# A change to a kernel

A Trainium2 kernel in raw Bass. Each change is traced through the code before it is run; then its result is given, and at the end why.

## The inputs

From the reference program:

~~~python
kernel_name = 'mk_macaron_d1_jaxref_r8_7745a9'
~~~

The reference program's inputs, by name, type and shape:

~~~text
L0_attn_x: float32 [8, 1024, 128]
L0_attn_Wq: float32 [128, 128]
L0_attn_bq: float32 [128]
L0_attn_Wk: float32 [128, 128]
L0_attn_bk: float32 [128]
L0_attn_Wv: float32 [128, 128]
L0_attn_bv: float32 [128]
L0_attn_Wo: float32 [128, 128]
L0_attn_bo: float32 [128]
L0_ffn_wqkv: float32 [2, 128, 1536]
L0_ffn_q_scale: float32 [2, 64]
L0_ffn_k_scale: float32 [2, 64]
L0_ffn_wo: float32 [2, 512, 128]
L0_ffn_ln_g: float32 [2, 128]
L0_ffn_ln_b: float32 [2, 128]
L0_ffn_w1: float32 [2, 128, 682]
L0_ffn_b1: float32 [2, 682]
L0_ffn_w2: float32 [2, 341, 128]
L0_ffn_b2: float32 [2, 128]
~~~

## The kernel

This version passes the check below. Parts that the changes do not touch are left out, as marked.

~~~python
from contextlib import ExitStack
import numpy as np
import concourse.bass as bass
from concourse import mybir
F32 = mybir.dt.float32
BF16 = mybir.dt.bfloat16
ACT = mybir.ActivationFunctionType
ALU = mybir.AluOpType
AX_X = mybir.AxisListType.X
P = 128
HEADS, DH, WIN = 8, 64, 64
INNER = HEADS * DH
HALF = P // 2
DEPTH = 2
LAYERS = 2 * DEPTH
HID = int(P * 4 * 2 / 3)
HID_CHUNKS = [(c, min(P, HID - c)) for c in range(0, HID, P)]
GROUP = 4
# ... lines 19 to 25 stand in the diff
def rotary_tables(n):
    half = np.arange(0, DH, 2, dtype=np.float32)
    inv_freq = (1.0 / (10000.0 ** (half / DH).astype(np.float64))).astype(np.float32)
    t = np.arange(n, dtype=np.float32)
    freqs = (t[:, None] * inv_freq[None, :]).astype(np.float64)
    base = ((half + 0.4 * DH) / (1.4 * DH)).astype(np.float32)
# ... lines 32 to 38 stand in the diff
    return out.astype(np.float32)
def window_masks():
    i = np.arange(P)[:, None] % WIN
# ... lines 42 to 47 left out
        self.L, self.row, self.n, self.m = L, row, n, m
class Group:
    def __init__(self, L, row, n, pairs, i):
        self.L, self.row, self.n, self.pairs, self.i = L, row, n, pairs, i
# ... lines 52 to 54 left out
def wait(engine, semaphore, value):
    if value > 0:
        engine.wait_ge(semaphore, value)
def before(t, k, times=1):
    return times * (t.n + 1 - k)
def macaron(nc, x_in, wq_in, bq_in, wk_in, bk_in, wv_in, bv_in, wo_att_in, bo_in,
            wqkv_in, qs_in, ks_in, wo_in, lng_in, lnb_in, w1_in, b1_in, w2_in, b2_in,
            rot_in, mask_in, id_in, out):
    B, N, D = x_in.shape
    MT = N // P
    NT = B * MT
    NG = NT // GROUP
# ... lines 67 to 71 left out
    with ExitStack() as ctx:
        sb = lambda n, s, dt=F32: ctx.enter_context(nc.sbuf_tensor(n, s, dt))
        sem = lambda n: ctx.enter_context(nc.semaphore(n))
        X = sb("X", [P, NT, D])
        Y = sb("Y", [P, NT, D])
        ident = sb("ident", [P, P])
        neg_half = sb("neg_half", [P, 16])
        ones_row = sb("ones_row", [1, P])
        psum = ctx.enter_context(nc.psum_tensor("psum", [P, 8 * BANK], F32))
        def bank(i, lo=0, hi=BANK, rows=slice(0, P)):
            return psum[rows, i * BANK + lo:i * BANK + hi]
        wqkv = sb("wqkv", [P, 3 * INNER])
        wo = sb("wo", [P, INNER // P, P])
# ... lines 85 to 95 left out
        mask = sb("mask", [P, 2, BANK], BF16)
        ident16 = sb("ident16", [P, P], BF16)
        windows16 = sb("windows16", [P, P], BF16)
# ... lines 99 to 114 stand in the diff
            sb(n, [P, MT]) for n in ("half_even", "half_diff", "half_diff_sq", "spread", "spread_eps"))
        mean, var_eps, rstd = (sb(n, [P, 2, MT]) for n in ("mean", "var_eps", "rstd"))
        hid2 = sb("hid2", [P, 2, GCOLS])
# ... lines 118 to 120 left out
        shared = sb("shared", [P, 10 * N])
        h = shared[:, 0:3 * N].rearrange("p (i m d) -> p i m d", i=3, m=MT)
# ... lines 123 to 135 stand in the diff
        xT = qk_cos[:]
# ... lines 137 to 155 left out
        (ident_in, consts_in, consts_done, wa_in, w1_in_sem, w2_in_sem, scales_in, b1_psum, tables_ready,
# ... lines 157 to 170 stand in the diff
         vo_ready, shift_ready, ones_done, g_scores, th_half_ready, th_full_ready, mix_ready, theta_ready,
         top_ready, bias_ready, g_probs_ready, pT_psum, pT_ready, out_psum, g_rsum_ready, g_o, x_ready) = map(
# ... lines 173 to 176 left out
        vprev_ready = [sem(f"vprev_ready{i}") for i in range(4)]
        h_in = [sem(f"h_in{i}") for i in range(3)]
        heads = lambda t: t.rearrange("p (h d) -> p h d", d=DH)
        def tile_at(L, row):
            return Tile(L, row, L * NT + row, row % MT) if 0 <= row < NT else None
        def group_at(L, row):
            return Group(L, row, L * NG + row, L * NP + row // 2, row % 2) if 0 <= row < NG else None
# ... lines 184 to 187 left out
        def fills(L, g):
            return over(L) and g - NG >= -4
# ... lines 190 to 212 left out
        def pair(L, g, c):
            k = 3 * (g - two_pairs_from(L)) + c
# ... lines 215 to 228 stand in the diff
                return None
# ... lines 230 to 234 left out
        def _(sp):
# ... lines 236 to 277 left out
            def load_global():
                sp.wait_ge(pv_ready, NT * DEPTH)
                for i, t in enumerate((wq_in, wk_in, wv_in, wo_att_in)):
                    sp.dma_start(w_att[:, i, :], t).then_inc(w_in, 16)
                for i, t in enumerate((bq_in, bk_in, bv_in)):
                    sp.dma_start(bias[:, i:i + 1], t.rearrange("(p o) -> p o", o=1)).then_inc(w_in, 16)
                sp.dma_start(bo, bo_in.rearrange("(o p) -> o p", o=1)).then_inc(w_in, 16)
            def store(b):
# ... lines 286 to 292 stand in the diff
                    sp.dma_start(vprev[0:WIN, t.m % 4], lo).then_inc(vprev_ready[t.m % 4], 16)
# ... lines 294 to 319 left out
            sp.dma_start(mask32, mask_in.rearrange("t p c -> p t c")).then_inc(consts_in, 16)
# ... lines 321 to 327 stand in the diff
        @block.gpsimd
# ... lines 329 to 340 stand in the diff
                wait(pool, z_ready, 2 * GROUP * (pairs - 1))
                nc.gpsimd.tensor_tensor(rstd[:, pairs % 2, :], var_eps[:, pairs % 2, :], neg_half[:, 0:MT],
                                        ALU.pow).then_inc(rstd_ready, 1)
            def normalise(T, rows):
# ... lines 345 to 350 left out
                nc.gpsimd.tensor_tensor(ln_rstd[:, q:q + n], ln_rstd[:, q:q + n], neg_half[:, 0:n],
                                        ALU.pow).then_inc(ln_root, 1)
                pool.wait_ge(ln_root, len(units))
                for i, row in enumerate(rows):
                    nc.gpsimd.tensor_scalar(Y[:, row, :], X[:, row, :], ln_moments[:, q + i, 0:1],
# ... lines 356 to 364 stand in the diff
                    deviation(L, 0)
                if s == NT - 1:
                    deviation(L, 1)
            def halves(L, g):
# ... lines 369 to 388 left out
        @block.scalar
# ... lines 390 to 406 stand in the diff
                x = x_bank(t)
                nc.scalar.copy(hT[0:HALF, t.m * P:(t.m + 1) * P], bank(x, 0, P, slice(0, HALF))).then_inc(hT_ready, 1)
# ... lines 409 to 415 stand in the diff
                wait(act, v_psum, before(t, 0))
# ... lines 417 to 423 stand in the diff
                    act.wait_ge(probsT_psum, 2 * t.n + i + 1)
                    wait(act, pv_ready, before(t, 1))
                    nc.scalar.copy(probsT[:, cols], bank(6 + i)).then_inc(probsT_ready, 1)
            def rotated(t):
                wait(act, scores_ready, before(t, 2))
                if t.row == 0 and t.L == DEPTH:
                    act.wait_ge(out_psum, NT)
                act.wait_ge(qkT_psum, 2 * t.n + 1)
                src = bank(0).rearrange("p (c n) -> p c n", n=P)
                nc.scalar.copy(kT[:, (t.m + 1) % 4, :, 0:WIN], src[:, :, WIN:P]).then_inc(kT_ready, 1)
                nc.scalar.copy(kT[:, t.m % 4, :, WIN:KT], src).then_inc(kT_ready, 1)
                act.wait_ge(qkT_psum, 2 * t.n + 2)
                nc.scalar.copy(qT[:, t.m % 2].rearrange("p c n -> p (c n)"), bank(qT_bank(t))).then_inc(qT_ready, 1)
            def normal(t):
                act.wait_ge(zT_psum, t.n + 1)
                wait(act, ag_psum, 3 * t.n)
                nc.scalar.copy(zT, bank(7 if t.row else 0)).then_inc(zT_ready, 1)
            def gated(t, c):
                size = HID_CHUNKS[c][1]
                act.wait_ge(ag_psum, 3 * t.n + c + 1)
                wait(act, hid_ready, 3 * t.n + c - 2)
                if c == 0:
                    act.wait_ge(b1_ready, 2 * t.L + 2)
# ... lines 447 to 478 stand in the diff
                gated(t, 0)
                if new:
                    tokens(new)
# ... lines 482 to 484 left out
                gated(t, 2)
                if new:
                    squares(new, 1)
# ... lines 488 to 494 stand in the diff
                for kind, i in first_pieces(L, g):
# ... lines 496 to 511 left out
            def global_slot(k):
                if t := query_at(k - 1):
# ... lines 514 to 519 left out
                    nc.scalar.activation(g_probs[:, q, :], theta[:, q, :], ACT.Exp, bias=bias_top[:, q:q + 1],
                                         scale=0.1).then_inc(g_probs_ready, 1)
# ... lines 522 to 547 left out
        def _(dve):
# ... lines 549 to 565 left out
            def gate_biases(L):
# ... lines 567 to 570 left out
                last = HID_CHUNKS[-1][1]
# ... lines 572 to 586 left out
            def maxima(t):
                for i in range(2):
                    s = bank(3 + i).rearrange("p (h k) -> p h k", k=P)
                    wait(dve, scores_ready, before(t, 0))
                    wait(dve, probs_ready, before(t, 1, 2))
# ... lines 592 to 620 stand in the diff
                    dve.wait_ge(tables_ready, 4 * t.L + 4)
                    if t.L == DEPTH:
                        dve.wait_ge(g_scores, NT)
                sin_part(t, 0)
                cos_part(t, 0)
            def keys(t):
                dve.wait_ge(sq_ready, 2 * t.n + 2)
                cos_part(t, 1)
                wait(dve, floor_ready, before(t, 1))
                nc.vector.tensor_reduce(ssq[:], sq[:].rearrange("p (h d) -> p h d", d=DH), AX_X,
# ... lines 631 to 638 stand in the diff
            def statistics(L, p):
                pairs = L * NP + p
                hp, q = h[:, pairs % 3], pairs % 2
                dve.wait_ge(h_in[pairs % 3], 48 * (pairs // 3 + 1))
                for m in range(MT):
                    nc.vector.bn_stats(stats[:, m, :], hp[:, m, :]).then_inc(stats_ready, 1)
                dve.wait_ge(stats_ready, MT * (pairs + 1))
# ... lines 646 to 666 left out
            def product(t, c):
                size = HID_CHUNKS[c][1]
                dve.wait_ge(gate_ready, 3 * t.n + c + 1)
                wait(dve, mlp_ready, t.n - 1)
                nc.vector.scalar_tensor_tensor(
                    out=hid[c][0:size, t.i, :], in0=bank(pair(t.L, t.row, c)[0][0], rows=slice(0, size)),
                    scalar=b1g[0:size, 0, c:c + 1], in1=gate[c][0:size, :],
                    op0=ALU.add, op1=ALU.mult).then_inc(hid_ready, 1)
# ... lines 675 to 691 left out
            def residual(t):
                dve.wait_ge(mlp_ready, t.n + 1)
                y = Y[:, t.row * GROUP:(t.row + 1) * GROUP, :].rearrange("p m d -> p (m d)")
                nc.vector.tensor_tensor(y, bank(6), y, ALU.add).then_inc(y_ready, 1)
                if t.L % DEPTH == DEPTH - 1:
                    half_done(t)
            def local_slot(L, s):
# ... lines 699 to 720 stand in the diff
                    keys(t)
# ... lines 722 to 734 left out
                if s == NT - 2:
                    centre(group_at(L, 1))
                if s == NT - 1:
# ... lines 738 to 745 stand in the diff
                if u := group_at(L, g + 1):
                    centre(u)
                if u := group_at(L, g - 2):
# ... lines 749 to 842 left out
            nc.vector.memset(neg_half[:], -0.5).then_inc(consts_done, 1)
            nc.vector.memset(ones_row[:], 1.0).then_inc(consts_done, 1)
# ... lines 845 to 851 stand in the diff
            dve.wait_ge(ident_in, 16)
            nc.vector.tensor_copy(ident16[:], ident[:]).then_inc(consts_done, 1)
# ... lines 854 to 860 left out
            residual(group_at(LAYERS - 1, NG - 2))
            residual(group_at(LAYERS - 1, NG - 1))
        @block.tensor
        def _(pe):
            def gate_offsets(L):
                pe.wait_ge(w1_in_sem, 16 * 9 * (L + 1))
                wait(pe, zT_ready, NG * L)
                if L == DEPTH:
                    pe.wait_ge(vo_ready, 3 * B)
                for half in range(2):
                    for c, (lo, size) in enumerate(HID_CHUNKS):
                        col = half * 3 + c
                        last = nc.tensor.matmul(bank(7, col, col + 1, slice(0, size)),
# ... lines 874 to 907 stand in the diff
                    last = nc.tensor.transpose(bank(7 if t.row else 0, k * P, (k + 1) * P), z[:, t.i, k, :], ident[:])
                last.then_inc(zT_psum, 1)
            def combine(t):
                if t.row == 0:
                    pe.wait_ge(w2_in_sem, 16 * 4 * (t.L + 1))
                pe.wait_ge(hid_ready, 3 * t.n + 3)
                if t.row:
                    pe.wait_ge(y_ready, t.n)
                for k in range(GROUP):
                    for c, (lo, size) in enumerate(HID_CHUNKS):
                        rows = size if c < NC - 1 else size + 1
                        last = nc.tensor.matmul(bank(6, k * P, (k + 1) * P),
                                                hid[c][0:rows, t.i, k * P:(k + 1) * P], w2[0:rows, c, :],
                                                start=(c == 0), stop=(c == NC - 1))
                last.then_inc(mlp_ready, 1)
# ... lines 923 to 929 stand in the diff
                    pe.wait_ge(pT_ready, 2 * NT)
                elif t.row == 0:
                    wait(pe, hid_ready, 3 * NG * t.L)
# ... lines 933 to 941 left out
                for hh in range(4):
                    for i in range(2):
# ... lines 944 to 948 left out
                        last = nc.tensor.matmul(bank(3 + i, hh * P, (hh + 1) * P, slice(WIN, P)), q[:, WIN:P],
                                                k[:, WIN:KT], start=False, stop=True, skip_group_check=True)
                last.then_inc(scores_ready, 1)
            def tokens_transpose(t):
                if t.L % DEPTH == 0:
# ... lines 954 to 963 stand in the diff
                    wait(pe, rot_ready, before(t, 1, 6))
                elif t.L == DEPTH:
                    pe.wait_ge(theta_ready, NT - 1)
# ... lines 967 to 997 stand in the diff
                    pe.wait_ge(wa_in, 32 * (t.L + 1))
                wait(pe, hT_ready, before(t, 0, 2))
                if i == 1:
# ... lines 1001 to 1008 stand in the diff
                    wait(pe, rot_ready, before(t, 1, 6))
                nc.tensor.matmul(bank(i), hT[:, t.m * P:(t.m + 1) * P], wqkv[:, i * INNER:(i + 1) * INNER],
# ... lines 1011 to 1018 stand in the diff
                nc.tensor.matmul(bank(v_bank(t)), hT[:, t.m * P:(t.m + 1) * P], wqkv[:, 2 * INNER:3 * INNER],
# ... lines 1020 to 1061 stand in the diff
                last.then_inc(qkT_psum, 1)
# ... lines 1063 to 1072 stand in the diff
                last.then_inc(qkT_psum, 1)
            def local_slot(L, s):
                tile = lambda d: tile_at(L, s + d)
                if s < 0:
                    if t := tile(4):
# ... lines 1078 to 1135 stand in the diff
                t = group_at(L, g)
                new = tile_at(L + 1, g - NG + 4) if fills(L, g) else None
# ... lines 1138 to 1146 left out
                gates(t, 2)
                if new:
# ... lines 1149 to 1155 stand in the diff
                combine(group_at(L, g - 1))
                if fills(L, g) and (u := tile_at(L + 1, g - NG + 2)):
                    keys_transpose(u)
                    queries_transpose(u)
            def prepare(n, kind, i):
                par, b = n % 2, piece_bank(n)
                if kind == "w" and i == 0:
                    pe.wait_ge(w_in, 16 * 8)
                    pe.wait_ge(hid_ready, 3 * (NG * (DEPTH - 1) + two_pairs_from(DEPTH - 1)))
                    for j in range(3):
                        last = nc.tensor.transpose(bank(0, j * P, (j + 1) * P), w_att[:, j, :], ident[:])
# ... lines 1167 to 1271 left out
~~~

## The check

Each version is built for the chip and then run in the instruction-level simulator with its race detector on. The run must end, and the outputs must be finite and agree with the reference within bounds. A version can fail by a data race, a semaphore race, a deadlock, NaN or inf, wrong values, a read of memory that it has not written, or a refusal by the build. The simulator fills memory that was never written with NaN and refuses most reads of bytes that still belong to an earlier tile.

## Change 1, to the kernel above

~~~diff
--- before.py
+++ after.py
@@ -19,7 +19,7 @@
 GCOLS = GROUP * P
 QK_SCALE = 8.0
 MASKED = -1e30
-HD1 = DH + 1
+NORM_SCALE = 256.0
 BANK = 512
 KT = WIN + P
 VU = P + 3
@@ -32,7 +32,7 @@
     power = (t - n // 2) / float(WIN // 2)
     scale = base[None, :].astype(np.float64) ** power[:, None].astype(np.float64)
     cos, sin = np.cos(freqs), np.sin(freqs)
-    q, k = QK_SCALE * scale, 1.0 / scale
+    q, k = NORM_SCALE * QK_SCALE * scale, NORM_SCALE / scale
     pair = lambda a, b: np.concatenate([a, b], axis=-1)
     out = np.stack([pair(cos * q, cos * q), pair(cos * k, cos * k),
                     pair(-sin * q, sin * q), pair(-sin * k, sin * k)])
@@ -99,16 +99,21 @@
         hT = sb("hT", [P, MT * P + 1])
         sq = sb("sq", [P, 2 * INNER])
         ssq = sb("ssq", [P, 16])
-        ssq_floor = sb("ssq_floor", [P, 16])
-        rnorm = sb("rnorm", [P, 16])
+        ssq_floor = sb("ssq_floor", [P, 2, 16])
+        least = sb("least", [P, 16])
+        log_ssq = sb("log_ssq", [P, 16])
+        rough = sb("rough", [P, 2, 16])
+        step = sb("step", [P, 3, 16])
+        rnorm = sb("rnorm", [P, 2, 16])
         qk_cos = sb("qk_cos", [P, 2, 2 * INNER])
         qk_sin = sb("qk_sin", [P, 2, 2 * INNER])
         qkr = sb("qkr", [P, 2 * INNER])
         qT = sb("qT", [P, 2, 4, P])
         kT = sb("kT", [P, 4, 4, KT])
-        v = sb("v", [P, 4, HEADS, HD1])
-        vprev = sb("vprev", [P, 4, HEADS, HD1])
+        v = sb("v", [P, 4, HEADS, DH])
+        vprev = sb("vprev", [P, 4, HEADS, DH])
         neg_max = sb("neg_max", [P, HEADS])
+        total_probs = sb("total_probs", [P, HEADS])
         rsum = sb("rsum", [P, HEADS])
         stats = sb("stats", [P, MT, 6])
         half_even, half_diff, half_diff_sq, spread, spread_eps = (
@@ -123,13 +128,12 @@
         z = shared[:, 3 * N:4 * N].rearrange("p (i k d) -> p i k d", i=2, k=GROUP)
         zT = shared[:, 4 * N:4 * N + GCOLS]
         gate2 = shared[:, 4 * N + GCOLS:5 * N]
-        o = shared[:, 5 * N:5 * N + INNER]
         oT = shared[:, 5 * N + INNER:6 * N]
         probsT = shared[:, 6 * N:7 * N]
-        probs = shared[:, 7 * N:8 * N]
+        probs = [shared[:, 7 * N:8 * N], shared[:, 9 * N:10 * N]]
         hid01 = shared[:, 8 * N:10 * N].rearrange("p (i c n) -> p i c n", i=2, c=2)
-        mask32 = probs.rearrange("p (t c) -> p t c", t=2)
-        gate = [probs[:, 0:GCOLS], probs[:, GCOLS:2 * GCOLS], gate2]
+        mask32 = probs[0].rearrange("p (t c) -> p t c", t=2)
+        gate = [probs[0][:, 0:GCOLS], probs[0][:, GCOLS:2 * GCOLS], gate2]
         hid = [hid01[:, :, 0, :], hid01[:, :, 1, :], hid2[:]]
         two = lambda lo: shared[:, lo * N:(lo + 2) * N].rearrange("p (i n) -> p i n", i=2)
         th_half, th_full, theta, g_probs, g_probsT = (two(2 * i) for i in range(5))
@@ -157,14 +161,14 @@
          w1g_ready, b1_ready, staged_T, hT_ready, qk_psum, v_psum, sq_ready, v_ready, ssq_ready, floor_ready,
          rnorm_ready, rot_ready, sum_ready, qkr_ready, qkT_psum, qT_ready, kT_ready,
          scores_ready, max_ready, probs_ready, probsT_psum, probsT_ready,
-         pv_ready, rsum_ready, o_ready, oT_psum, oT_ready, attn_ready, x1_ready,
+         pv_ready, total_ready, rsum_ready, share_ready, log_ready, rough_ready, step_ready, oT_ready, attn_ready, x1_ready,
          stats_ready, var_ready, eps_ready, rstd_ready, z_ready, zT_psum, zT_ready, ag_psum,
          gate_ready, hid_ready, mlp_ready, y_ready, half_ready, zero_row,
          ln_stat, ln_var, ln_eps, ln_root, ln_ready, stored) = map(sem, """ident_in consts_in consts_done wa_in
          w1_in_sem w2_in_sem scales_in b1_psum tables_ready w1g_ready b1_ready staged_T hT_ready qk_psum v_psum
          sq_ready v_ready ssq_ready floor_ready rnorm_ready rot_ready sum_ready qkr_ready
          qkT_psum qT_ready kT_ready scores_ready max_ready probs_ready probsT_psum probsT_ready
-         pv_ready rsum_ready o_ready oT_psum oT_ready attn_ready x1_ready stats_ready
+         pv_ready total_ready rsum_ready share_ready log_ready rough_ready step_ready oT_ready attn_ready x1_ready stats_ready
          var_ready eps_ready rstd_ready z_ready zT_psum zT_ready ag_psum gate_ready hid_ready
          mlp_ready y_ready half_ready zero_row ln_stat ln_var ln_eps ln_root ln_ready stored""".split())
         (w_in, wt_psum, wt_ready, fold_psum, fold_ready, xT_psum, xT_ready, proj_psum, proj_ready, vo_psum,
@@ -215,14 +219,16 @@
             if k >= 0:
                 return ((2, 3), (4, 5))[k % 2], 3 if k < 2 else 2
             if g == 0:
-                return ((0, 1), (4, 6), (0, 1))[c], None
+                return ((0, 1), (4, 3), (0, 1))[c], None
             return ((2, 3), (4, 5), (0, 1))[c], 3
         def x_bank(t):
             return 1 if t.L and t.row < 5 else 6
         def v_bank(t):
-            return 0 if t.L and t.row < 3 else 5
+            return 0 if t.L and t.row < 2 else 5
         def qT_bank(t):
             return 1 if t.L and t.row < 2 else 2
+        def refined(t):
+            return t.L * (NT - 4) + t.row - 4
         def norm_units(L, s):
             lo = 2 * (s + 4) + 6
             if L % DEPTH:
@@ -286,7 +292,7 @@
                 sp.wait_ge(half_ready, NG + 2 * (b + 1))
                 sp.dma_start(out_rows[b], X[:, b * MT:(b + 1) * MT, :]).then_inc(stored, 16)
             def local_slot(L, s):
-                if t := tile_at(L, s + 3):
+                if t := tile_at(L, s + 2):
                     wait(sp, v_ready, before(t, 0))
                     sp.dma_start(vprev[WIN:P, t.m % 4], v[0:WIN, t.m % 4]).then_inc(vprev_ready[t.m % 4], 16)
                     lo = v[WIN:P, (t.m - 1) % 4] if t.m else v[0:WIN, 0]
@@ -321,7 +327,6 @@
             load_gates(0)
             for b in range(2, B):
                 load_rows(b)
-            sp.wait_ge(consts_done, 3)
             program(local_slot, mlp_slot, global_slot)
             store(B - 1)
             sp.wait_ge(stored, 16 * B)
@@ -329,12 +334,32 @@
         def _(pool):
             def root(t):
                 wait(pool, floor_ready, before(t, 0))
-                wait(pool, qkr_ready, before(t, 1))
-                nc.gpsimd.tensor_tensor(rnorm[:], ssq_floor[:], neg_half[:], ALU.pow).then_inc(rnorm_ready, 1)
+                wait(pool, qkr_ready, before(t, 2))
+                nc.gpsimd.tensor_tensor(rnorm[:, t.m % 2, :], ssq_floor[:, t.m % 2, :], neg_half[:],
+                                        ALU.pow).then_inc(rnorm_ready, 1)
+            def refine(t):
+                i, r = refined(t), rough[:, t.m % 2, :]
+                pool.wait_ge(rough_ready, i + 1)
+                nc.gpsimd.tensor_tensor(step[:, 0, :], r, r, ALU.mult).then_inc(step_ready, 1)
+                pool.wait_ge(step_ready, 3 * i + 1)
+                nc.gpsimd.tensor_tensor(step[:, 1, :], step[:, 0, :], ssq_floor[:, t.m % 2, :],
+                                        ALU.mult).then_inc(step_ready, 1)
+                pool.wait_ge(step_ready, 3 * i + 2)
+                nc.gpsimd.tensor_scalar(step[:, 2, :], step[:, 1, :], -0.5, 1.5, ALU.mult,
+                                        ALU.add).then_inc(step_ready, 1)
+                pool.wait_ge(step_ready, 3 * i + 3)
+                wait(pool, qkr_ready, before(t, 2))
+                nc.gpsimd.tensor_tensor(rnorm[:, t.m % 2, :], r, step[:, 2, :], ALU.mult).then_inc(rnorm_ready, 1)
             def total(t):
                 wait(pool, rot_ready, before(t, 0, 6))
                 both = qk_cos[:, t.m % 2, :]
                 nc.gpsimd.tensor_tensor(both, both, qk_sin[:, t.m % 2, :], ALU.add).then_inc(sum_ready, 1)
+            def shares(t):
+                wait(pool, rsum_ready, before(t, 0))
+                for i in range(2):
+                    part = probs[t.m % 2][:, i * BANK:(i + 1) * BANK].rearrange("p (h k) -> p h k", k=P)
+                    nc.gpsimd.tensor_tensor(part, part, rsum[:, 4 * i:4 * i + 4].unsqueeze(2).to_broadcast([P, 4, P]),
+                                            ALU.mult).then_inc(share_ready, 1)
             def deviation(L, p):
                 pairs = L * NP + p
                 wait(pool, eps_ready, pairs + 1)
@@ -356,9 +381,14 @@
                                             ln_rstd[:, q + i:q + i + 1], ALU.subtract, ALU.mult).then_inc(ln_ready, 1)
             units = []
             def local_slot(L, s):
-                if t := tile_at(L, s + 4):
+                if s < 0 and (t := tile_at(L, s + 4)):
                     root(t)
                     total(t)
+                if s >= 1 and (t := tile_at(L, s + 3)):
+                    total(t)
+                    refine(t)
+                if t := tile_at(L, s):
+                    shares(t)
                 if rows := norm_units(L, s):
                     normalise(2 * NT * (L // DEPTH) + rows[0], rows)
                 if s == NT - 3:
@@ -390,17 +420,26 @@
         def _(act):
             def exponents(t, i):
                 act.wait_ge(max_ready, 2 * t.n + i + 1)
-                wait(act, probsT_psum, before(t, 1, 2))
+                wait(act, probsT_psum, before(t, 2, 2))
                 if t.row == 0 and t.L == DEPTH:
                     act.wait_ge(out_psum, NT)
                 for c in range(4 * i, 4 * i + 4):
-                    last = nc.scalar.activation(probs[:, c * P:(c + 1) * P], bank(3 + i, (c % 4) * P, (c % 4 + 1) * P),
+                    last = nc.scalar.activation(probs[t.m % 2][:, c * P:(c + 1) * P],
+                                                bank(3 + i, (c % 4) * P, (c % 4 + 1) * P),
                                                 ACT.Exp, bias=neg_max[:, c:c + 1])
                 last.then_inc(probs_ready, 1)
             def squares(t, i):
                 act.wait_ge(qk_psum, 2 * t.n + i + 1)
                 wait(act, ssq_ready, before(t, 1))
-                nc.scalar.activation(sq[:, i * INNER:(i + 1) * INNER], bank(i), ACT.Square).then_inc(sq_ready, 1)
+                nc.scalar.activation(sq[:, i * INNER:(i + 1) * INNER], bank(i), ACT.Square,
+                                     scale=NORM_SCALE).then_inc(sq_ready, 1)
+            def rough_root(t):
+                i = refined(t)
+                wait(act, floor_ready, before(t, 0))
+                nc.scalar.activation(log_ssq[:], ssq_floor[:, t.m % 2, :], ACT.Ln).then_inc(log_ready, 1)
+                act.wait_ge(log_ready, i + 1)
+                wait(act, rnorm_ready, before(t, 2))
+                nc.scalar.activation(rough[:, t.m % 2, :], log_ssq[:], ACT.Exp, scale=-0.5).then_inc(rough_ready, 1)
             def tokens(t):
                 wait(act, staged_T, before(t, 0))
                 wait(act, v_psum, before(t, MT - 1))
@@ -409,7 +448,7 @@
                 nc.scalar.copy(hT[HALF:P, t.m * P + 1:(t.m + 1) * P + 1],
                                bank(x, 0, P, slice(HALF, P))).then_inc(hT_ready, 1)
             def outputs(t):
-                wait(act, oT_psum, before(t, 0))
+                wait(act, pv_ready, before(t, 0))
                 wait(act, attn_ready, before(t, 1))
                 nc.scalar.copy(oT, bank(5)).then_inc(oT_ready, 1)
             def values(t):
@@ -417,7 +456,7 @@
                 wait(act, pv_ready, before(t, 4))
                 if u := tile_at(t.L, t.row - 3):
                     act.wait_ge(vprev_ready[u.m % 4], 32 * (u.n // 4 + 1))
-                nc.scalar.copy(v[:, t.m % 4, :, 0:DH], heads(bank(v_bank(t)))).then_inc(v_ready, 1)
+                nc.scalar.copy(v[:, t.m % 4], heads(bank(v_bank(t)))).then_inc(v_ready, 1)
             def weights(t):
                 for i in range(2):
                     cols = slice(i * BANK, (i + 1) * BANK)
@@ -447,32 +486,40 @@
                 nc.scalar.activation(gate[c][0:size, :], bank(pair(t.L, t.row, c)[0][1], rows=slice(0, size)),
                                      ACT.Gelu, bias=b1g[0:size, 1, c:c + 1]).then_inc(gate_ready, 1)
             def local_slot(L, s):
-                if t := tile_at(L, s + 4):
+                if s == 0:
+                    nc.scalar.preload_act_table_set("natural_log_exp_and_others")
+                if s <= 0 and (t := tile_at(L, s + 4)):
                     tokens(t)
-                if t := tile_at(L, s - 2):
-                    outputs(t)
-                if s == NT:
-                    gated(group_at(L, 0), 0)
-                    gated(group_at(L, 0), 1)
-                if s == NT + 1:
-                    gated(group_at(L, 0), 2)
-                    normal(group_at(L, 1))
                 if t := tile_at(L, s):
                     exponents(t, 0)
                 if t := tile_at(L, s + 4):
                     squares(t, 0)
                 if t := tile_at(L, s):
                     exponents(t, 1)
-                if t := tile_at(L, s + 3):
-                    values(t)
+                if s == NT:
+                    gated(group_at(L, 0), 0)
+                    gated(group_at(L, 0), 1)
+                if t := tile_at(L, s - 1):
+                    weights(t)
+                if s >= 0 and (t := tile_at(L, s + 5)):
+                    tokens(t)
                 if t := tile_at(L, s + 4):
                     squares(t, 1)
-                if t := tile_at(L, s):
-                    weights(t)
+                if s < 0 and (t := tile_at(L, s + 2)):
+                    values(t)
                 if t := tile_at(L, s + 2):
                     rotated(t)
+                if t := tile_at(L, s - 1):
+                    outputs(t)
+                if s >= 0 and (t := tile_at(L, s + 2)):
+                    values(t)
+                if s >= 1 and (t := tile_at(L, s + 3)):
+                    rough_root(t)
                 if s == NT - 2:
                     normal(group_at(L, 0))
+                if s == NT + 1:
+                    gated(group_at(L, 0), 2)
+                    normal(group_at(L, 1))
             def mlp_slot(L, g):
                 t = group_at(L, g)
                 new = tile_at(L + 1, g - NG + 4) if fills(L, g) else None
@@ -488,7 +535,7 @@
                 if u := group_at(L, g + 1):
                     normal(u)
                 if fills(L, g):
-                    if u := tile_at(L + 1, g - NG + 3):
+                    if u := tile_at(L + 1, g - NG + 2):
                         values(u)
                     if u := tile_at(L + 1, g - NG + 2):
                         rotated(u)
@@ -592,29 +639,23 @@
                     nc.vector.tensor_reduce(neg_max[:, 4 * i:4 * i + 4], s, AX_X, ALU.max,
                                             negate=True).then_inc(max_ready, 1)
             def sums(t):
-                wait(dve, pv_ready, before(t, 0))
-                wait(dve, o_ready, before(t, 1, 2))
-                for i, bk in enumerate((7, 2)):
-                    pv = bank(bk, 0, 4 * HD1).rearrange("p (h d) -> p h d", d=HD1)
-                    nc.vector.reciprocal(rsum[:, 4 * i:4 * i + 4], pv[:, :, DH]).then_inc(rsum_ready, 1)
-            def shares(t):
-                dve.wait_ge(rsum_ready, 2 * t.n + 2)
-                wait(dve, oT_psum, before(t, 1))
-                for i, bk in enumerate((7, 2)):
-                    pv = bank(bk, 0, 4 * HD1).rearrange("p (h d) -> p h d", d=HD1)
-                    nc.vector.tensor_tensor(
-                        heads(o)[:, 4 * i:4 * i + 4, :], pv[:, :, 0:DH],
-                        rsum[:, 4 * i:4 * i + 4].unsqueeze(2).to_broadcast([P, 4, DH]),
-                        ALU.mult).then_inc(o_ready, 1)
+                for i in range(2):
+                    part = probs[t.m % 2][:, i * BANK:(i + 1) * BANK].rearrange("p (h k) -> p h k", k=P)
+                    dve.wait_ge(probs_ready, 2 * t.n + i + 1)
+                    nc.vector.tensor_reduce(total_probs[:, 4 * i:4 * i + 4], part, AX_X, ALU.add).then_inc(total_ready, 1)
+            def inverse_sums(t):
+                dve.wait_ge(total_ready, 2 * t.n + 2)
+                wait(dve, share_ready, before(t, 1, 2))
+                nc.vector.reciprocal(rsum[:], total_probs[:]).then_inc(rsum_ready, 1)
             def norms(t):
                 wait(dve, rnorm_ready, before(t, 0))
                 wait(dve, sum_ready, before(t, 0))
                 wait(dve, qkT_psum, before(t, 1, 2))
                 nc.vector.tensor_tensor(heads(qkr[:]), heads(qk_cos[:, t.m % 2, :]),
-                                        rnorm[:].unsqueeze(2).to_broadcast([P, 16, DH]),
+                                        rnorm[:, t.m % 2, :].unsqueeze(2).to_broadcast([P, 16, DH]),
                                         ALU.mult).then_inc(qkr_ready, 1)
             def queries(t):
-                dve.wait_ge(sq_ready, 2 * t.n + 1)
+                dve.wait_ge(qk_psum, 2 * t.n + 1)
                 wait(dve, sum_ready, before(t, 2))
                 wait(dve, qkr_ready, before(t, 2))
                 if t.row == 0:
@@ -631,8 +672,8 @@
                                         ALU.add).then_inc(ssq_ready, 1)
                 sin_part(t, 1)
                 wait(dve, ssq_ready, before(t, 0))
-                wait(dve, rnorm_ready, before(t, 1))
-                nc.vector.tensor_scalar_max(ssq_floor[:], ssq[:], 1e-24).then_inc(floor_ready, 1)
+                wait(dve, rnorm_ready, before(t, 2))
+                nc.vector.tensor_tensor(ssq_floor[:, t.m % 2, :], ssq[:], least[:], ALU.max).then_inc(floor_ready, 1)
             def add_heads(t):
                 wait(dve, attn_ready, before(t, 0))
                 nc.vector.tensor_tensor(Y[:, t.row, :], bank(3, 0, P), Y[:, t.row, :], ALU.add).then_inc(x1_ready, 1)
@@ -699,22 +740,20 @@
                 if s == 0 and L % DEPTH:
                     residual(group_at(L - 1, NG - 2))
                     residual(group_at(L - 1, NG - 1))
-                if s == NT + 1:
-                    product(group_at(L, 0), 1)
                 if t := tile_at(L, s):
                     maxima(t)
-                if t := tile_at(L, s - 1):
-                    sums(t)
                 if s == NT - 2:
                     centre(group_at(L, 0))
+                if t := tile_at(L, s + 4):
+                    queries(t)
                 if t := tile_at(L, s + 2):
                     norms(t)
-                if t := tile_at(L, s - 1):
-                    shares(t)
-                if t := tile_at(L, s + 4):
-                    queries(t)
-                if t := tile_at(L, s - 2):
+                if t := tile_at(L, s):
+                    sums(t)
+                if s <= NT and (t := tile_at(L, s - 2)):
                     add_heads(t)
+                if t := tile_at(L, s):
+                    inverse_sums(t)
                 if s == 0:
                     gate_biases(L)
                 if t := tile_at(L, s + 4):
@@ -738,8 +777,10 @@
                     statistics(L, 1)
                 if s == NT:
                     product(group_at(L, 0), 0)
+                    product(group_at(L, 0), 1)
                 if s == NT + 1:
                     product(group_at(L, 0), 2)
+                    add_heads(tile_at(L, s - 2))
             def mlp_slot(L, g):
                 t = group_at(L, g)
                 new = tile_at(L + 1, g - NG + 4) if fills(L, g) else None
@@ -845,7 +886,7 @@
             dve.wait_ge(loaded[0], 16)
             for lo in (0, 2, 4):
                 moments(lo, range(lo, lo + 2))
-            nc.vector.memset(v[:, :, :, DH:HD1], 1.0).then_inc(consts_done, 1)
+            nc.vector.memset(least[:], NORM_SCALE ** 2 * 1e-24).then_inc(consts_done, 1)
             nc.vector.memset(hT[HALF:P, 0:1], 0.0).then_inc(consts_done, 1)
             nc.vector.memset(h[0:1, :, 0, HALF:P], 0.0).then_inc(consts_done, 1)
             nc.vector.memset(hid2[:], 1.0).then_inc(consts_done, 1)
@@ -874,34 +915,39 @@
                                                 w1[:, half * HID + lo:half * HID + lo + size], lnb[:, 0:1],
                                                 start=True, stop=True)
                 last.then_inc(b1_psum, 1)
-            def gates(t, c):
+            def gates(t, c, halves=(0, 1)):
                 banks, lag = pair(t.L, t.row, c)
                 lo, size = HID_CHUNKS[c]
                 if c == 0:
                     pe.wait_ge(zT_ready, t.n + 1)
-                if t.row == 0 and c == 0:
+                if 0 not in halves:
+                    pass
+                elif t.row == 0 and c == 0:
                     pe.wait_ge(w1g_ready, t.L + 1)
                     pe.wait_ge(rot_ready, 6 * NT * (t.L + 1))
                 elif t.row == 0 and c == 1:
                     pe.wait_ge(probs_ready, 2 * NT * (t.L + 1))
-                    pe.wait_ge(probsT_ready, 2 * NT * (t.L + 1) - 1)
                 elif t.row == 0:
                     pe.wait_ge(hid_ready, 3 * t.n + 1)
+                elif t.row == 1 and c == 0:
+                    pe.wait_ge(hid_ready, 3 * (t.n - 1) + 2)
+                    pe.wait_ge(x1_ready, NT * (t.L + 1))
                 else:
                     pe.wait_ge(hid_ready, 3 * t.n + c + 1 - lag)
-                if t.row == 1 and c == 0:
-                    pe.wait_ge(x1_ready, NT * (t.L + 1))
-                for half in range(2):
+                if t.row == 1 and c == 1:
+                    pe.wait_ge(oT_ready, NT * (t.L + 1))
+                for half in halves:
                     last = nc.tensor.matmul(bank(banks[half], rows=slice(0, size)),
                                             w1g[:, half * HID + lo:half * HID + lo + size], zT,
                                             start=True, stop=True)
-                last.then_inc(ag_psum, 1)
+                if 1 in halves:
+                    last.then_inc(ag_psum, 1)
             def normal_transpose(t):
                 pe.wait_ge(z_ready, GROUP * (t.n + 1))
                 if t.row == 0:
                     pe.wait_ge(kT_ready, 2 * NT * (t.L + 1))
                 elif t.row == 1:
-                    pe.wait_ge(o_ready, 2 * NT * (t.L + 1))
+                    pe.wait_ge(probsT_ready, 2 * NT * (t.L + 1))
                 else:
                     pe.wait_ge(zT_ready, t.n)
                 for k in range(GROUP):
@@ -923,7 +969,6 @@
             def scores(t):
                 wait(pe, qT_ready, before(t, 0))
                 wait(pe, kT_ready, before(t, 0, 2))
-                wait(pe, x1_ready, before(t, 3))
                 wait(pe, probs_ready, before(t, 1, 2))
                 if t.row == 0 and t.L == DEPTH:
                     pe.wait_ge(theta_ready, NT)
@@ -954,10 +999,14 @@
                     pe.wait_ge(ln_ready, 2 * NT * (t.L // DEPTH) + t.row + 1)
                 else:
                     pe.wait_ge(y_ready, (t.L - 1) * NG + t.row // GROUP + 1)
-                if x_bank(t) == 6 and t.row < 5:
+                if x_bank(t) == 6 and t.row < 6:
                     wait(pe, hT_ready, before(t, 1, 2))
+                    if t.L == DEPTH and t.row == 5:
+                        pe.wait_ge(g_o, NT)
+                    elif t.row == 5:
+                        wait(pe, y_ready, NG * t.L)
                 elif x_bank(t) == 6:
-                    wait(pe, probsT_ready, 2 * (t.n - 5) + 1)
+                    wait(pe, probsT_ready, 2 * (t.n - 6) + 1)
                 elif u := tile_at(t.L, t.row - 3):
                     wait(pe, qT_ready, before(u, 0))
                 elif t.row:
@@ -967,31 +1016,21 @@
                 else:
                     wait(pe, hid_ready, 3 * (t.L * NG - 4))
                 nc.tensor.transpose(bank(x_bank(t), 0, P), Y[:, t.row, :], ident[:]).then_inc(staged_T, 1)
-            def heads_transpose(t):
-                wait(pe, o_ready, before(t, 0, 2))
-                if u := tile_at(t.L, t.row + 4):
+            def weigh_values(t):
+                pe.wait_ge(vprev_ready[t.m % 4], 32 * (t.n // 4 + 1))
+                if u := tile_at(t.L, t.row + 3):
                     wait(pe, v_ready, before(u, 0))
                 else:
                     wait(pe, oT_ready, before(t, 1))
-                for c in range(INNER // P):
-                    last = nc.tensor.transpose(bank(5, c * P, (c + 1) * P), o[:, c * P:(c + 1) * P], ident[:])
-                last.then_inc(oT_psum, 1)
-            def weigh_values(t):
-                pe.wait_ge(vprev_ready[t.m % 4], 32 * (t.n // 4 + 1))
-                if u := tile_at(t.L, t.row + 2):
-                    wait(pe, qT_ready, before(u, 0))
-                wait(pe, o_ready, before(t, 1, 2))
                 pe.wait_ge(probsT_ready, 2 * t.n + 2)
-                for h in range(HEADS):
-                    at_h = (h % 2) * BANK + (h // 2) * P
-                    col = (h % 4) * HD1
-                    bk = (7, 2)[h // 4]
-                    nc.tensor.matmul(bank(bk, col, col + HD1, slice(WIN, P)),
-                                     probsT[:, at_h + WIN:at_h + P], v[:, t.m % 4, h, :],
-                                     start=True, stop=True)
-                    last = nc.tensor.matmul(bank(bk, col, col + HD1, slice(0, WIN)),
-                                            probsT[:, at_h:at_h + WIN], vprev[:, t.m % 4, h, :],
-                                            start=True, stop=True)
+                for hh in range(HEADS // 2):
+                    for w, keys in enumerate((vprev, v)):
+                        for i in range(2):
+                            at = i * BANK + hh * P + w * WIN
+                            last = nc.tensor.matmul(bank(5, hh * P + w * WIN, hh * P + (w + 1) * WIN,
+                                                         slice(DH * i, DH * i + DH)),
+                                                    keys[:, t.m % 4, 2 * hh + i, :], probsT[:, at:at + WIN],
+                                                    start=True, stop=True)
                 last.then_inc(pv_ready, 1)
             def project_qk(t, i):
                 if t.row == 0 and i == 0:
@@ -1001,8 +1040,6 @@
                     wait(pe, rot_ready, before(t, 1, 6))
                 elif u := tile_at(t.L, t.row - 3):
                     wait(pe, kT_ready, before(u, 0, 2))
-                elif t.row == 2 and t.L:
-                    wait(pe, v_ready, t.n - 1)
                 elif t.row == 0 and t.L == DEPTH:
                     pe.wait_ge(theta_ready, NT - 1)
                 else:
@@ -1011,8 +1048,9 @@
                                  start=True, stop=True).then_inc(qk_psum, 1)
             def project_v(t):
                 if v_bank(t) == 0:
-                    wait(pe, rot_ready, 6 * (t.n + 1) + 3)
-                elif u := tile_at(t.L, t.row - 5):
+                    wait(pe, rot_ready, 6 * (t.n + 2) + 3)
+                    wait(pe, sq_ready, 2 * (t.n + 2) + 1)
+                elif u := tile_at(t.L, t.row - 4):
                     wait(pe, oT_ready, before(u, 0))
                 else:
                     wait(pe, v_ready, before(t, 1))
@@ -1020,42 +1058,34 @@
                                  start=True, stop=True).then_inc(v_psum, 1)
             def project_out(t):
                 wait(pe, oT_ready, before(t, 0))
-                if u := tile_at(t.L, t.row + 2):
-                    pe.wait_ge(probs_ready, 2 * u.n + 1)
+                if u := tile_at(t.L, t.row + 3):
+                    wait(pe, qT_ready, before(u, 0))
                 else:
                     wait(pe, x1_ready, before(t, 1))
                 for c in range(INNER // P):
-                    last = nc.tensor.matmul(bank(3, 0, P), oT[:, c * P:(c + 1) * P], wo[:, c, :],
+                    last = nc.tensor.matmul(bank(2, 0, P), oT[:, c * P:(c + 1) * P], wo[:, c, :],
                                             start=(c == 0), stop=(c == INNER // P - 1))
                 last.then_inc(attn_ready, 1)
             def weights_transpose(t, i):
-                pe.wait_ge(probs_ready, 2 * t.n + i + 1)
+                pe.wait_ge(share_ready, 2 * t.n + i + 1)
                 wait(pe, probsT_ready, before(t, 1, 2))
-                if t.row == 0:
-                    if i == 0 and t.L == DEPTH:
-                        pe.wait_ge(g_o, NT)
-                    elif i == 0 and t.L:
-                        wait(pe, y_ready, NG * t.L)
-                    elif i == 0:
-                        pe.wait_ge(hT_ready, before(tile_at(t.L, 4), 0, 2))
-                    else:
-                        pe.wait_ge(b1_ready, 2 * t.L + 2)
-                elif i == 1:
-                    wait(pe, o_ready, before(t, 1, 2))
-                elif u := tile_at(t.L, t.row + 4):
+                if i == 1 and t.row == 0:
+                    pe.wait_ge(b1_ready, 2 * t.L + 2)
+                elif i == 0 and (u := tile_at(t.L, t.row + 5)):
                     wait(pe, hT_ready, before(u, 0, 2))
                 for c in range(4 * i, 4 * i + 4):
                     last = nc.tensor.transpose(bank(6 + i, (c % 4) * P, (c % 4 + 1) * P),
-                                               probs[:, c * P:(c + 1) * P], ident[:])
+                                               probs[t.m % 2][:, c * P:(c + 1) * P], ident[:])
                 last.then_inc(probsT_psum, 1)
             def keys_transpose(t):
                 wait(pe, qkr_ready, before(t, 0))
                 if u := tile_at(t.L, t.row + 2):
                     pe.wait_ge(rot_ready, 6 * u.n + 3)
+                    pe.wait_ge(sq_ready, 2 * u.n + 1)
                 else:
                     wait(pe, kT_ready, before(t, 1, 2))
                 if t.row < 2 and t.L:
-                    pe.wait_ge(v_ready, t.n + 2)
+                    pe.wait_ge(v_ready, t.n + 1)
                 for c in range(4):
                     last = nc.tensor.transpose(bank(0, c * P, (c + 1) * P),
                                                qkr[:, INNER + c * P:INNER + (c + 1) * P], ident[:])
@@ -1063,10 +1093,10 @@
             def queries_transpose(t):
                 if t.row < 2 and t.L:
                     pe.wait_ge(rot_ready, 6 * (t.n + 3))
-                elif t.row < 3:
+                elif t.row < 4:
                     wait(pe, qT_ready, before(t, 1))
-                elif u := tile_at(t.L, t.row - 3):
-                    wait(pe, o_ready, before(u, 0, 2))
+                elif u := tile_at(t.L, t.row - 4):
+                    wait(pe, x1_ready, before(u, 0))
                 for c in range(4):
                     last = nc.tensor.transpose(bank(qT_bank(t), c * P, (c + 1) * P),
                                                qkr[:, c * P:(c + 1) * P], ident[:])
@@ -1078,58 +1108,50 @@
                         tokens_transpose(t)
                         project_qk(t, 0)
                         project_qk(t, 1)
-                    if t := tile(3):
+                    if t := tile(2):
                         project_v(t)
+                        keys_transpose(t)
+                        queries_transpose(t)
+                elif s < NT:
+                    if s == 0:
+                        tokens_transpose(tile(4))
+                        if L % DEPTH:
+                            combine(group_at(L - 1, NG - 1))
+                        if L == 0:
+                            pe.wait_ge(consts_done, 10)
+                    scores(tile(0))
+                    if t := tile(4):
+                        project_qk(t, 0)
+                        project_qk(t, 1)
+                    if t := tile(-2):
+                        project_out(t)
+                    if t := tile(2):
+                        project_v(t)
+                    if s == 0:
+                        gate_offsets(L)
+                    if t := tile(-1):
+                        weights_transpose(t, 0)
+                        weights_transpose(t, 1)
+                    if t := tile(5):
+                        tokens_transpose(t)
                     if t := tile(2):
                         keys_transpose(t)
                         queries_transpose(t)
-                elif s == 0:
-                    tokens_transpose(tile(4))
-                    if L % DEPTH:
-                        combine(group_at(L - 1, NG - 1))
-                    project_qk(tile(4), 0)
-                    if L == 0:
-                        pe.wait_ge(consts_done, 10)
-                    scores(tile(0))
-                    project_v(tile(3))
-                    project_qk(tile(4), 1)
-                    gate_offsets(L)
-                    weights_transpose(tile(0), 0)
-                    weights_transpose(tile(0), 1)
-                    keys_transpose(tile(2))
-                    queries_transpose(tile(2))
-                elif s < NT:
-                    scores(tile(0))
-                    if t := tile(4):
-                        tokens_transpose(t)
-                    if t := tile(-2):
-                        heads_transpose(t)
-                    weigh_values(tile(-1))
-                    if t := tile(4):
-                        project_qk(t, 0)
-                    if t := tile(3):
-                        project_v(t)
-                    if t := tile(4):
-                        project_qk(t, 1)
-                    if t := tile(-2):
-                        project_out(t)
-                    weights_transpose(tile(0), 0)
-                    weights_transpose(tile(0), 1)
-                    if t := tile(2):
-                        keys_transpose(t)
-                        queries_transpose(t)
+                    if t := tile(-1):
+                        weigh_values(t)
                     if s == NT - 2:
                         normal_transpose(group_at(L, 0))
                     if s == NT - 1:
                         gates(group_at(L, 0), 0)
                 elif s == NT:
-                    heads_transpose(tile(-2))
+                    project_out(tile(-2))
                     gates(group_at(L, 0), 1)
+                    weights_transpose(tile(-1), 0)
+                    weights_transpose(tile(-1), 1)
+                    gates(group_at(L, 0), 2, halves=(0,))
                     weigh_values(tile(-1))
-                    project_out(tile(-2))
+                    gates(group_at(L, 0), 2, halves=(1,))
                 else:
-                    heads_transpose(tile(-2))
-                    gates(group_at(L, 0), 2)
                     normal_transpose(group_at(L, 1))
                     project_out(tile(-2))
             def mlp_slot(L, g):
@@ -1149,7 +1171,7 @@
                     project_qk(new, 1)
                 if u := group_at(L, g + 1):
                     normal_transpose(u)
-                if fills(L, g) and (u := tile_at(L + 1, g - NG + 3)):
+                if fills(L, g) and (u := tile_at(L + 1, g - NG + 2)):
                     project_v(u)
                 if len(pieces) > 1:
                     prepare(0, *pieces[1])
~~~

### Trace

1. The diff in order, without judgement:
- `NORM_SCALE` replaces `HD1`. Both q and k rotary tables gain a factor of 256.
- SBUF: `ssq_floor` and `rnorm` become two-deep; `least`, `log_ssq`, `rough`, `step` and `total_probs` are new; `v` and `vprev` lose a column.
- `shared`: `o` goes; `probs` becomes a list at 7N and 9N.
- Semaphores: `total_ready`, `share_ready`, `log_ready`, `rough_ready`, `step_ready` in; `o_ready`, `oT_psum` out.
- Bank helpers: `pair`, `v_bank`; new `refined`.
- SP: vprev copies for row s+2; one `consts_done` wait removed.
- Pool: `root` only for s<0, `refine` for s>=1, `shares` on `probs`.
- ACT: scaled squares, `rough_root`, new slot order, table preload.
- DVE: `sums`, `inverse_sums`, changed waits in `norms`/`queries`/`keys`, and a new order in `local_slot`.
- PE: bank reuse waits, `weigh_values` straight into bank 5, projection into bank 2, new slot order.

2. Scale. Is the normalisation still consistent? `scale=NORM_SCALE` gives sq = (256x)^2, so the root is 1/(256|x|). The tables carry `NORM_SCALE`, and the floor becomes `NORM_SCALE ** 2 * 1e-24`. The factors cancel in each product.

3. Space. New bytes per partition: ssq_floor 64, least 64, log_ssq 64, rough 128, step 192, rnorm 64, total_probs 32, in all 608. `v` and `vprev` give back 2*4*8*4 = 256. Growth is 352 bytes, which is small. Three more semaphores is a small growth too.

4. `probs[1]` lies at 9N:10N, which is `hid01` with i=1. Can `exponents` of row 1 overwrite what `combine(group_at(L - 1, NG - 1))` still reads? PE issues that combine before `scores(tile(0))`. `exponents` of row 1 waits for `max_ready`, hence for row 1's scores. Matmuls complete in program order on TensorE, so the combine has finished by then.

5. `refine` counters. Row 4 of L=0 gives `refined` = 0. ACT waits `log_ready` 1 and increments `rough_ready` to 1. Pool waits rough 1, then step 1, 2, 3, and increments `rnorm_ready`, which rows 0 to 3 took to 4. Row NT-1 gives NT-5, and L=1 row 4 gives NT-4, so the numbering is continuous. `rough` is reused after `rnorm_ready` of t-2. These counts agree.

6. DVE order in `local_slot`. The new text runs: `maxima` of row s, `centre`, then `if t := tile_at(L, s + 4): queries(t)`, and only then `if t := tile_at(L, s + 2): norms(t)`. Before the change, `norms` of row s+2 stood ahead of `queries` of row s+4. Does any wait in `queries` need that `norms`?

7. `queries(t)` still has two context lines: `wait(dve, sum_ready, before(t, 2))` and `wait(dve, qkr_ready, before(t, 2))`. `before` returns `times * (t.n + 1 - k)`, so both values are t.n - 1. The printed increment of `qkr_ready` is at the end of `norms`: `ALU.mult).then_inc(qkr_ready, 1)`, one per tile. The wait in `queries(t)` therefore asks for `norms` of tile t-2. For t = row s+4 that is row s+2, the tile whose `norms` now follows in the same slot.

8. Run by hand, L=0:
- s=-4: `queries(0)` has value -1, which `wait` skips. `norms` has no row -2.
- s=-3: `queries(1)` has value 0, skipped. `norms` has no row -1.
- s=-2: `queries(2)`: first `dve.wait_ge(qk_psum, 5)`, which PE can supply, since `project_qk` of row 2 has no need of row 0's keys. Next `sum_ready` >= 1, supplied by Pool's `total(0)` at s=-4. Next `qkr_ready` >= 1. No `norms` has run; `norms(0)` is the next statement on this same engine. The semaphore is 0.

9. Could PE stall earlier instead at `qk_psum` 5? `project_qk(t, i)` has `wait(pe, rot_ready, before(t, 1, 6))` in two branches, at most 12 for row 2, which the six parts each of rows 0 and 1 on DVE supply. Either way DVE does not pass. In order on PE at s=-2, the row 2 projections come before `keys_transpose(tile(2))` of row 0, so PE then stops at `wait(pe, qkr_ready, before(t, 0))` = 1 as well.

10. Is there another producer of `qkr_ready`? The printed users are Pool (`root`, `refine`), PE (`keys_transpose`) and DVE (`queries`), and all of them wait. Pool `root(t)` waits `before(t, 2)` and PE waits `before(t, 0)`, both counting one increment per tile. Another increment would break that numbering. The order also has a purpose: `norms(t-2)` reads `qk_cos[:, t.m % 2, :]`, which the parts of `queries(t)` overwrite.

11. Can the wait be overtaken? The Trainium skill, in "PSUM — Partial Sum Buffer", states that the VectorE queue is strict FIFO. `norms(0)` therefore cannot start ahead of the wait before `queries(2)`'s work. The block holds on every schedule. A middle trip shows the same: at s=5, `queries(9)` asks for 8, while slots to s=4 have given `norms` for rows 0 to 6, or 7.

12. Other places, briefly. At s=NT the gates of group 0 write `probs[0]`. The last even row, NT-2, is transposed at s=NT-1 ahead of `gates(group_at(L, 0), 0)`, so the overlay is ordered. `least` takes over the memset increment of the `v` ones column, so `consts_done` 10 is kept.

13. Weighing. Scaling, storage and refinement close. The DVE self-wait in slot -2 of the first layer is certain and comes before any output: `queries(2)` needs `qkr_ready` 1, which only the later `norms(0)` on that queue supplies. PE stops behind it, as do the engines that need its tiles. The forecast is a deadlock.

Verdict before the run: it deadlocks (chance of passing: 3 in 100).

### Result

The version failed with a data race.

~~~text
PsumBankConflict: PSUM bank conflict (core 0): DVE READ(psum) and the earlier Activation READ(psum) both use PSUM bank 0, partitions 0-31, and nothing orders them: the earlier instruction is Activation instruction #3 and engine DVE is only synchronized with Activation instructions through #2.
Prior Instruction I-5532 : ACT Activation wait:S[qk_psum]>=1 out=[dt.float32@sq_set:[[1024, 128], [1, 512]]] in=[dt.float32@psum_set:[[4096, 128], [1, 512]], 0, 256, 0] func=ActivationFunctionType.Square  update:S[sq_ready]++1
Current Instruction I-19110 : DVE TensorTensor wait:S[tables_ready]>=4 out=[dt.float32@qk_sin_set:[[2048, 128], [64, 8], [1, 32]]] in=[dt.float32@psum_set+32:[[4096, 128], [64, 8], [1, 32]], dt.float32@sin_set:[[1024, 128], [0, 8], [1, 32]]] op=AluOpType.mult  update:S[rot_ready]++1
~~~

## Trying a fix

DVE TensorTensor I-19110 and ACT Square I-5532 both read PSUM bank 0, with nothing ordering them. `queries` now waits for `qk_psum`; the old `sq_ready` 2 * t.n + 1 put DVE after `squares(t, 0)`, so that wait must return. The run stopped before step 8's deadlock: `norms(0)` must precede `queries(2)`. Two more slips stand in the printed lines. `project_out` writes bank 2, but `add_heads` still reads bank 3, where `scores` no longer waits for `x1_ready`; reading bank 2 matches the new waits. At slot 1, ACT `outputs(0)` waits for `pv_ready` 1, PE `weigh_values(0)` first waits for `v_ready` 4, and `values(3)` stands behind `outputs(0)`. Bank 5 must be emptied first, so `values` has to precede `outputs`.

~~~diff
--- before.py
+++ after.py
@@ -510,8 +510,8 @@
                 if t := tile_at(L, s + 2):
                     rotated(t)
+                if s >= 0 and (t := tile_at(L, s + 2)):
+                    values(t)
                 if t := tile_at(L, s - 1):
                     outputs(t)
-                if s >= 0 and (t := tile_at(L, s + 2)):
-                    values(t)
                 if s >= 1 and (t := tile_at(L, s + 3)):
                     rough_root(t)
@@ -656,5 +656,5 @@
                                         ALU.mult).then_inc(qkr_ready, 1)
             def queries(t):
-                dve.wait_ge(qk_psum, 2 * t.n + 1)
+                dve.wait_ge(sq_ready, 2 * t.n + 1)
                 wait(dve, sum_ready, before(t, 2))
                 wait(dve, qkr_ready, before(t, 2))
@@ -677,5 +677,5 @@
             def add_heads(t):
                 wait(dve, attn_ready, before(t, 0))
-                nc.vector.tensor_tensor(Y[:, t.row, :], bank(3, 0, P), Y[:, t.row, :], ALU.add).then_inc(x1_ready, 1)
+                nc.vector.tensor_tensor(Y[:, t.row, :], bank(2, 0, P), Y[:, t.row, :], ALU.add).then_inc(x1_ready, 1)
             def statistics(L, p):
                 pairs = L * NP + p
@@ -745,8 +745,8 @@
                 if s == NT - 2:
                     centre(group_at(L, 0))
+                if t := tile_at(L, s + 2):
+                    norms(t)
                 if t := tile_at(L, s + 4):
                     queries(t)
-                if t := tile_at(L, s + 2):
-                    norms(t)
                 if t := tile_at(L, s):
                     sums(t)
~~~

`sq_ready` orders the two readers of bank 0, and `norms` ahead of `queries` supplies `qkr_ready`. `values(s + 2)` needs only `pv_ready` through row s-2, so moving it ahead of `outputs(s - 1)` closes no new cycle. Bank 2 is guarded by `qT_ready` and `x1_ready` on both sides. No count or space changes. The left-out feed-forward slots and further reordered banks remain the risk, since the first run stopped early. Chance of passing: 66 in 100.

The patched version passed the check.

The run confirms the four hunks together, in the simulator and not on a chip; none was run alone. The patch cures the fault and gives up the overlap of `squares(t, 0)` with DVE's reads. The `sq_ready` waits in `project_v` and `keys_transpose` are now implied by `rot_ready` and could go. The forecast's "needs only `pv_ready`" is false: `values` also waits for `v_psum` and for `vprev_ready` of row s-1.

## Why change 1 failed

The Trainium skill's PSUM page gives the rule: two engines may not access one bank and quadrant together, reads against reads included. Before the change, the wait on the completion of `squares` kept DVE off the bank. A chip would be exposed wherever the reads overlap in time: that page reports ScalarE-read with VectorE-read raising `PSUM_COLLISION` on 20 of 20 executes, mostly with wrong data.

The trace in hindsight. Step 8 quoted `dve.wait_ge(qk_psum, 5)` and asked only whether PE can supply the count, never what the replaced `sq_ready` wait had ordered. Step 1 listed changed waits in `queries`, and no later step set the old wait against the new one. It also listed changed waits in `norms`, which is false: there the diff changes only the `rnorm` operand.

Step 13 named the wrong first failure. The collision arises for row 0 in slot -4, before the self-wait at `queries(2)` in slot -2. That self-wait recounts correctly, but no run showed it: the first stopped earlier, and the patched version puts `norms` ahead of `queries`.

Step 12 treated the other places only briefly. It never paired `project_out`, moved to `bank(2, 0, P)`, with `add_heads`, which still read bank 3. Nor did any step set the new ACT order of `outputs` and `values` against the `v_ready` wait in `weigh_values`. The effect of neither was run alone.

To carry over. When a wait on one PSUM reader's completion is replaced by a wait on the producer, list every other engine that the producer's increment releases onto that bank. Two reads of one bank and quadrant by different engines need an order too.
